# A change to a kernel

A Trainium2 kernel in raw Bass. Each change is traced through the code before it is run; then its result is given, and at the end why.

## The inputs

From the reference program:

~~~python
kernel_name = 'mk_xattn_ffn_d1_seqx_r8_32c9e2'
~~~

The reference program's inputs, by name, type and shape:

~~~text
x: float32 [8, 256, 128]
ctx_1024: float32 [8, 64, 128]
L0_xattn_Wq: float32 [128, 128]
L0_xattn_bq: float32 [128]
L0_xattn_Wk: float32 [128, 128]
L0_xattn_bk: float32 [128]
L0_xattn_Wv: float32 [128, 128]
L0_xattn_bv: float32 [128]
L0_xattn_Wo: float32 [128, 128]
L0_xattn_bo: float32 [128]
L0_ffn_norm1_w: float32 [128]
L0_ffn_norm2_w: float32 [128]
L0_ffn_Wq: float32 [128, 128]
L0_ffn_Wdkv: float32 [64, 128]
L0_ffn_Wuk: float32 [128, 64]
L0_ffn_Wuv: float32 [128, 64]
L0_ffn_Wo: float32 [128, 128]
L0_ffn_ln_g: float32 [64]
L0_ffn_ln_b: float32 [64]
L0_ffn_gate_w: float32 [4, 128]
L0_ffn_gate_b: float32 [4]
L0_ffn_W1: float32 [4, 512, 128]
L0_ffn_b1: float32 [4, 512]
L0_ffn_W2: float32 [4, 128, 512]
L0_ffn_b2: float32 [4, 128]
~~~

## The kernel

This version passes the check below. Parts that the changes do not touch are left out, as marked.

~~~python
from contextlib import ExitStack
import concourse.bass as bass
import numpy as np
from concourse import mybir
# ... lines 5 to 10 stand in the diff
P = 128
B, T, D = 8, 256, 128
S = 64
TT = T // P
NT = B * TT
PAIRS = B // 2
LN_EPS, RMS_EPS = 1e-5, 1e-6
# ... lines 18 to 21 left out
H, DH, L = 16, 8, 64
SCALE = float(DH) ** -0.5
SROWS = 4 * DH + 1
RING = 4
CHUNK = 2 * (T + P)
UNITS = H // 2
MAXU = 3 * H // 4
WQ, WQR, WDKV, WOF, N1, N2, ROPE = 0, 128, 256, 320, 448, 449, 450
WUK, WUKR, WUV, LNG, LNB = 962, 1090, 1218, 1346, 1347
# ... lines 31 to 40 stand in the diff
        def sem(name):
            return ctx.enter_context(nc.semaphore(name))
        PS = ctx.enter_context(nc.psum_tensor("PS", [P, 8, 512], F32))
        X = sb("X", [P, NT, D])
        XB = sb("XB", [P, NT, D])
        XN = sb("XN", [P, NT, D])
        w1 = sb("w1", [P, PACK1])
# ... lines 48 to 53 left out
        half = sb("half", [P, 2 * NT])
# ... lines 55 to 61 left out
        prod = sb("prod", [P, 4, 512])
# ... lines 63 to 71 left out
        w2 = sb("w2", [P, PACK2])
        ident = sb("ident", [P, P])
# ... lines 74 to 91 left out
        vst = sb("vst", [P, 2, TT, H, P])
# ... lines 93 to 98 left out
        attnT = sb("attnT", [P, T])
        EX = [PS[:, 2 * n:2 * n + 2, :].rearrange("p a b -> p (a b)") for n in range(2)]
        AV = PS[:, 6, :]
        def blocks(a, first):
            return bass.AP(a.tensor, a.offset + first, [list(a.ap[0]), [P * H // 2, 2 * TT], [P + DH, H // 2], [1, DH]])
        MISC = PS[:, 7, :]
        def tile_of(a, b, t=0, n=1):
# ... lines 106 to 128 stand in the diff
        prep_pe, hT_sb, q_tmp, q_sum, q_hi, q_ok = (sem(n) for n in (
            "prep_pe", "hT_sb", "q_tmp", "q_sum", "q_hi", "q_ok"))
        lat_sb, l_stats, l_aggr, l_eps, l_rstd, latn_ok, latT_sb = (sem(n) for n in (
            "lat_sb", "l_stats", "l_aggr", "l_eps", "l_rstd", "latn_ok", "latT_sb"))
        k_tmp, k_sum, k_hi, k_ok, v_sb = (sem(n) for n in ("k_tmp", "k_sum", "k_hi", "k_ok", "v_sb"))
# ... lines 134 to 141 stand in the diff
            "stats_a", "stats_b", "var_eps", "rstd_ok", "xn_ok", "xb_ok"))
        consts, bias_rows = sem("consts"), sem("bias_rows")
        fold_pe, fold_sb, kqv_pe, kqv_sb = sem("fold_pe"), sem("fold_sb"), sem("kqv_pe"), sem("kqv_sb")
        kdft_pe, kdft_sb, xdft_pe, prod_ok, cross_ok = (sem(n) for n in (
# ... lines 146 to 163 stand in the diff
        def settle(eng, b):
            if not isinstance(b, int):
                eng.sem_inc(settled, 1)
        def stack(sp, b, par):
            wait(sp, sc_pe, UNITS * (b - 1))
# ... lines 169 to 182 left out
        def _(sp):
            for c in range(4):
                sp.dma_start(X[:, 4 * c:4 * c + 4, :],
                             x[2 * c:2 * c + 2].rearrange("b (h p) d -> p (b h) d", p=P)).then_inc(x_in[c], 16)
            sp.dma_start(iv[:], inv).then_inc(iv_in, 16)
            sp.wait_ge(soft_ok, 1)
            for b in range(0, B, 2):
# ... lines 190 to 195 stand in the diff
                if has(i + 2):
# ... lines 197 to 207 stand in the diff
            act.activation(mneg[:, half, :], MISC[0:H // 2, 0:T], ACT.Copy, scale=-1.0).then_inc(m_neg, 1)
        def prep_act(act, b, u):
            if u == 3:
                act.wait_ge(prep_pe, 6 * b + 1)
                act.activation(hT[:], MISC[:, 0:T], ACT.Copy).then_inc(hT_sb, 1)
            if u == 5:
                act.wait_ge(prep_pe, 6 * b + 3)
                wait(act, latn_ok, TT * b)
                act.activation(lat[:].rearrange("p t l -> p (t l)"), MISC[:, 0:TT * L], ACT.Copy).then_inc(lat_sb, 1)
            if u == 6:
                act.wait_ge(prep_pe, 6 * b + 4)
                act.activation(latT[:], MISC[0:L, 0:T], ACT.Identity, bias=w2[0:L, LNB:LNB + 1],
                               scale=w2[0:L, LNG:LNG + 1]).then_inc(latT_sb, 1)
# ... lines 221 to 230 stand in the diff
            act.wait_ge(topk, 4)
            act.activation(work[:, 1, :], mean[:], ACT.Exp, bias=tot[:, 0:1]).then_inc(mean_exp, 1)
            act.wait_ge(soft_ok, 1)
            for b in range(1, B, 2):
                rows = soft[b:b + 1, 193:194]
# ... lines 236 to 239 left out
            for i, par in steps(act, -2, 8):
                for u in range(UNITS):
# ... lines 242 to 249 left out
                    if u == 1 and has(i + 1):
                        b = i + 1
                        act.wait_ge(prep_pe, 6 * b + 6)
                        wait(act, av_pe, UNITS * (b - 1))
                        act.activation(blocks(vst[:, 1 - par], 0),
                                       MISC[:, 0:T].rearrange("p (n h d) -> p n h d", n=2 * TT, h=H // 2),
                                       ACT.Copy).then_inc(v_sb, 1)
                    if has(i + 2):
# ... lines 258 to 272 stand in the diff
            settle(pool, n)
            for blocks in (p[:, 0:2 * T].rearrange("p (h q) -> p h q", h=2)[:, :, 0:P],
                           p[:, 2 * T:CHUNK].rearrange("p (h q) -> p h q", h=2)):
                pool.affine_select(out=blocks, in_=blocks, compare_op=ALU.is_ge, fill=0.0, base=0,
                                   pattern=[[0, 2], [1, P]], channel_multiplier=-1).then_inc(mask_ok, 1)
        @block.gpsimd
        def _(pool):
# ... lines 280 to 282 left out
            pool.affine_select(out=ident[:], in_=ident[:], compare_op=ALU.not_equal, fill=1.0, base=0,
                               pattern=[[-1, P]], channel_multiplier=1).then_inc(ids, 1)
            pool.affine_select(out=causal[:], in_=causal[:], compare_op=ALU.is_ge, fill=-1.0e30, base=0,
                               pattern=[[0, 4], [-1, P]], channel_multiplier=1).then_inc(ids, 1)
# ... lines 287 to 290 left out
            for c in range(4):
# ... lines 292 to 295 left out
                pool.tensor_tensor(rstd[:, 4 * c:4 * c + 4, 1:2], rstd[:, 4 * c:4 * c + 4, 0:1],
                                   half[:, 0:4].rearrange("p (a b) -> p a b", b=1), ALU.pow).then_inc(rstd_ok, 1)
            pool.wait_ge(w1_in, 16)
            for c in range(4):
# ... lines 300 to 306 stand in the diff
                    if u == 1 and has(i + 2):
                        b = i + 2
                        pool.wait_ge(a_aggr, TT * (b + 1))
                        wait(pool, hs_ok, TT * b)
                        settle(pool, b)
# ... lines 312 to 317 left out
                    if u == 5 and has(i + 2):
                        b = i + 2
                        pool.wait_ge(l_aggr, TT * (b + 1))
                        wait(pool, latn_ok, TT * b)
                        settle(pool, b)
# ... lines 323 to 338 stand in the diff
                pe.wait_ge(m_in[0], 16 * (b + 1))
            if u == 4:
                pe.wait_ge(m_in[1], 16 * (b + 1))
            wait(pe, exp_ok, n - 1)
# ... lines 343 to 345 left out
            for j in range(2):
                ins = pe.matmul(EX[u % 2][:, 2 * T + P * j:2 * T + P * j + P], ks[:, par, 2 * u + j, P:T],
# ... lines 348 to 363 left out
        def maxima(pe, b, par, v):
# ... lines 365 to 378 left out
            else:
# ... lines 380 to 383 left out
                ins = pe.matmul(bank, identb[:], causal[:].rearrange("p a b -> p (a b)"),
                                start=False, stop=True, skip_group_check=True)
            ins.then_inc(max_pe, 1)
        def turn_maxima(pe, b, par, half):
# ... lines 388 to 394 left out
            else:
                pe.wait_ge(m_neg, 2 * b + 1)
            for t in range(TT):
                ins = pe.transpose(MISC[0:H // 2, P * t:P * t + P], mx[:, par, t, 8 * half:8 * half + 8], ident[:])
            ins.then_inc(m_pe, 1)
# ... lines 400 to 407 stand in the diff
            if u == 4:
                pe.wait_ge(hT_sb, b + 1)
                pe.matmul(MISC[:, 0:T], w2[:, WQ:WQ + P], hT[:], start=True, stop=True)
                pe.matmul(MISC[:, T:2 * T], w2[:, WQR:WQR + P], hT[:], start=True, stop=True).then_inc(prep_pe, 1)
            if u == 5:
                pe.wait_ge(q_tmp, b + 1)
                for t in range(TT):
                    ins = pe.matmul(MISC[:, L * t:L * t + L], hT[:, P * t:P * t + P], w2[:, WDKV:WDKV + L],
                                    start=True, stop=True)
# ... lines 417 to 422 stand in the diff
                ins.then_inc(prep_pe, 1)
            if u == 7:
                pe.wait_ge(latT_sb, b + 1)
                wait(pe, m_neg, 2 * b - 1)
                pe.matmul(MISC[:, 0:T], w2[0:L, WUK:WUK + P], latT[:], start=True, stop=True)
# ... lines 428 to 430 left out
        def _(pe):
# ... lines 432 to 450 left out
            for par in range(2):
                for f in range(2):
                    for h in range(TT):
                        pe.wait_ge(xn_ok, NT)
                        ins = pe.matmul(PS[:, 2 * par + f, :].rearrange("p (a b) -> p a b", b=P),
# ... lines 456 to 468 left out
            for b in range(B):
                rows = slice(S * (b % 2), S * (b % 2) + S)
                for h in range(TT):
                    at = T * (b // 2 % 2) + P * h
                    ins = pe.matmul(PS[:, 2 * (b % 2) + b // 4, at:at + P], circ[rows, b // 2, P * h:P * h + P],
                                    kqv[rows, b // 2, 129:257], start=True, stop=True)
                ins.then_inc(x1_pe, 1)
            pe.wait_ge(ids, 4)
# ... lines 477 to 483 stand in the diff
                    if u >= 2 and has(i):
                        weigh(pe, i, par, u - 2)
                    if u < 2 and has(i - 1):
                        weigh(pe, i - 1, 1 - par, UNITS - 2 + u)
                    if u == 0 and has(i):
                        turn_maxima(pe, i, par, 1)
                    if u == 1 and has(i + 1):
                        b = i + 1
                        pe.wait_ge(k_tmp, b + 1)
                        wait(pe, m_neg, 2 * b)
                        for t in range(TT):
# ... lines 495 to 547 stand in the diff
                dve.tensor_scalar(XN[:, t, :], X[:, t, :], mv[:, t, 0:1], rstd[:, t, 1:2],
                                  ALU.subtract, ALU.mult).then_inc(xn_ok, 1)
        def rotate(dve, b, n, filled, tmp, total, high, done):
            dve.wait_ge(prep_pe, filled)
            dve.tensor_tensor(rope[:], MISC, w2[:, ROPE:ROPE + 512], ALU.mult).then_inc(tmp, 1)
# ... lines 553 to 593 left out
        def row_max(dve, b, par, v):
# ... lines 595 to 597 left out
            if r < 2:
                dve.tensor_reduce(mx[:, par, 1, 4 * g + 2 * r:4 * g + 2 * r + 2],
                                  bank.rearrange("p (h k) -> p h k", h=2), AX_X, ALU.max).then_inc(max_ok, 1)
# ... lines 601 to 606 stand in the diff
            dve.tensor_scalar(w2[:, WQ:WDKV + L], w2[:, WQ:WDKV + L], w2[:, N1:N1 + 1], None,
                              ALU.mult).then_inc(w2_ok, 1)
            dve.memset(ks[4 * DH:SROWS], 1.0).then_inc(w2_ok, 1)
            dve.memset(vst[:], 0.0).then_inc(vst_ok, 1)
# ... lines 611 to 671 left out
            dve.tensor_scalar(soft[:].rearrange("p (a b) -> p a b", a=2), work[:, 0:1, :].broadcast_to([B, 2, T]),
                              tot[:, 2:3], None, ALU.mult).then_inc(soft_ok, 1)
            dve.wait_ge(xb_ok, NT)
            for n in range(4):
                par, g = n % 2, n // 2
# ... lines 677 to 691 stand in the diff
                        dve.reciprocal(rec[:], AV[P // 2:P, :]).then_inc(rec_ok, 1)
                        dve.wait_ge(rec_ok, b + 1)
# ... lines 694 to 756 stand in the diff
    forth = np.concatenate([np.cos(w * np.outer(t, f)), np.cos(np.pi * t)[:, None],
                            -np.sin(w * np.outer(t, f[1:]))], 1)
    delay = (-t) % T
    back = np.concatenate([2 * np.cos(w * np.outer(f, delay)), np.cos(np.pi * delay)[None],
# ... lines 761 to 766 left out
def rotation():
    half = DH // 2
# ... lines 769 to 772 left out
def kernel(**inputs):
# ... lines 774 to 777 left out
    ff = lambda n: a["L0_ffn_" + n]
    ctx_t = a["ctx_1024"][:, ::-1, :].reshape(PAIRS, 2 * S, D).transpose(2, 0, 1).reshape(D, PAIRS * 2 * S)
    pack1 = np.concatenate([xa("Wk").T, xa("Wv").T, xa("Wq").T, xa("bq")[:, None], xa("Wo"), xa("bk")[:, None],
                            xa("bv")[:, None], ctx_t, np.broadcast_to(xa("bo"), (P, D))], 1)
    rows = np.arange(D).reshape(H, DH)
    by_feature, partner = rows.T.reshape(D), np.roll(rows, DH // 2, axis=1).T.reshape(D)
    low = np.concatenate([ff("Wuk")[by_feature].T, ff("Wuk")[partner].T, ff("Wuv").T, ff("ln_g")[:, None],
                          ff("ln_b")[:, None]], 1)
    low = np.concatenate([low, low])
    pack2 = np.concatenate([ff("Wq")[by_feature].T, ff("Wq")[partner].T, ff("Wdkv").T, ff("Wo").T,
# ... lines 788 to 804 stand in the diff
~~~

## The check

Each version is built for the chip and then run in the instruction-level simulator with its race detector on. The run must end, and the outputs must be finite and agree with the reference within bounds. A version can fail by a data race, a semaphore race, a deadlock, NaN or inf, wrong values, a read of memory that it has not written, or a refusal by the build. The simulator fills memory that was never written with NaN and refuses most reads of bytes that still belong to an earlier tile. The race detector takes semaphore waits and drains, with what follows from them, as order. Queue order serves between TensorE's matmuls and transposes, except in the row-tile case below; on another engine it does not order a compute instruction's write after an earlier compute instruction's read, whatever the distance. It also counts as data races, when nothing orders them, two engines on one PSUM bank and 32-partition quadrant, reads included; two matmuls from different row tiles of one tiling mode into one bank and quadrant; and two Pool instructions in which different Q7 cores both read or both write the same 16 partitions, the cores being counted from each operand's start partition. A wait on an engine's compute instruction covers its earlier compute instructions. Most reads of SBUF or PSUM bytes last written under another tensor's name are refused, padding included.

## Change 1, to the kernel above

~~~diff
--- before.py
+++ after.py
@@ -5,6 +5,7 @@
 F32 = mybir.dt.float32
 F16 = mybir.dt.float16
 BF16 = mybir.dt.bfloat16
+I32 = mybir.dt.int32
 ALU = mybir.AluOpType
 ACT = mybir.ActivationFunctionType
 AX_X = mybir.AxisListType.X
@@ -31,10 +32,16 @@
 PACK2 = 1348
 E, HID = 4, 512
 HK = HID // P
-GROUPS = NT // 4
-W1, W2, B1, GATE, GB, B2 = 0, 2048, 4096, 4112, 4116, 4120
-PACK3 = B2 + E * D
-def build(nc, x, pack1, dft_x, dft_k, inv, pack2, pack3, out):
+REGION = TT * B + 1
+SLOTS = NT + E - 1
+RING3 = 4
+ROW = 2 * D + 1
+NOWHERE = 2 * NT * P
+W1, W2, TOKEN = 0, 2048, 4096
+PACK3 = TOKEN + NT + 1
+GATE, N2ROW, GB, RANK, EDGE, SLOT, SLOTP, B1, B2 = 0, 512, 640, 644, 648, 712, 731, 750, 2798
+PACK4 = B2 + E * D
+def build(nc, x, pack1, dft_x, dft_k, inv, pack2, pack3, pack4, sorted_rows, out):
     with ExitStack() as ctx:
         def sb(name, shape, dt=F32):
             return ctx.enter_context(nc.sbuf_tensor(name, shape, dt))
@@ -106,23 +113,56 @@
             return a[:].rearrange("p n d -> p (n d)")[:, bass.ds(b * T + t * P, n * P)]
         settled = sem("settled")
         w3 = sb("w3", [P, PACK3])
-        y = vst[:, 1, 0].rearrange("p h c -> p (h c)").rearrange("p (t d) -> p t d", d=D)
-        yT = vst[:, 1, 1].rearrange("p h c -> p (h c)")
-        ssq = sb("ssq", [P, NT])
-        sqe = sb("sqe", [P, NT])
-        rr = sb("rr", [P, NT])
-        logit = sb("logit", [P, NT, E])
-        hit = sb("hit", [P, NT, E])
-        lead = sb("lead", [P, NT, 1])
-        rank = sb("rank", [P, NT, E])
-        ones = sb("ones", [1, P])
-        hid = vst[:, 0].rearrange("p a h c -> p (a h c)").rearrange("p (n k t) -> p n k t", n=2, k=HK)
-        tmp = sb("tmp", [P, 4, D])
-        acc = sb("acc", [P, 4, D])
-        w3_in, w3_ok, y_ok, yT_pe, yT_ok, gate_pe, gate_ok, rank_ok = (sem(n) for n in (
-            "w3_in", "w3_ok", "y_ok", "yT_pe", "yT_ok", "gate_pe", "gate_ok", "rank_ok"))
-        hid_pe, hid_ok, out_pe, tmp_ok, acc_ok, sum_ok = (sem(n) for n in (
-            "hid_pe", "hid_ok", "out_pe", "tmp_ok", "acc_ok", "sum_ok"))
+        w4 = sb("w4", [P, PACK4])
+        tri = sb("tri", [P, P], BF16)
+        onesb = sb("onesb", [P, P], BF16)
+        blank = sb("blank", [P, ROW])
+        rows = sb("rows", [P, 2, TT, ROW])
+        sq = sb("sq", [P, TT, P], BF16)
+        ssq = sb("ssq", [P, TT])
+        sqe = sb("sqe", [P, TT])
+        rr = sb("rr", [P, TT])
+        dot = sb("dot", [P, TT, E, D], BF16)
+        logit = sb("logit", [P, TT, E])
+        lead = sb("lead", [P, TT, 1])
+        tied = sb("tied", [P, TT, E])
+        hit = sb("hit", [P, TT, E], BF16)
+        cum = sb("cum", [P, E], BF16)
+        place = sb("place", [P, TT, E])
+        pos = sb("pos", [P, 2, TT], I32)
+        pad_at = sb("pad_at", [1, E], I32)
+        full = sb("full", [1, E, NT])
+        count = sb("count", [1, E])
+        ends = sb("ends", [1, E])
+        beyond = sb("beyond", [1, SLOTS, E])
+        skip = sb("skip", [1, SLOTS, E])
+        shift = sb("shift", [1, E])
+        base = sb("base", [1, SLOTS])
+        chosen = sb("chosen", [1, SLOTS])
+        slot_row = sb("slot_row", [1, SLOTS], I32)
+        slot_w = sb("slot_w", [1, SLOTS], I32)
+        slot_b = sb("slot_b", [1, SLOTS], I32)
+        late, used = vst[:].rearrange("p a t h c -> p (a t h c)"), 0
+        def view(*shape):
+            nonlocal used
+            n = int(np.prod(shape))
+            used += n
+            names = "abc"[:len(shape)]
+            dims = {c: m for c, m in zip(names, shape)}
+            return late[:, used - n:used].rearrange(f"p ({' '.join(names)}) -> p {' '.join(names)}", **dims)
+        srt = view(RING3, ROW)
+        yT, hb, hT3, res, fin = view(2, D), view(2, HID), view(2, HK, P), view(2, D), view(2, D)
+        where = sb("where", [P, 2], I32)
+        w3_in, w3_ok, w4_in, w4_ok, blank_ok = (sem(n) for n in ("w3_in", "w3_ok", "w4_in", "w4_ok", "blank_ok"))
+        ssq_ok, sqe_ok, rr_ok, xs_ok, rows_ok, logit_ok, choice, hit_ok, place_pe, place_ok, pos_ok, cum_ok = (
+            sem(n) for n in ("ssq_ok", "sqe_ok", "rr_ok", "xs_ok", "rows_ok", "logit_ok", "choice", "hit_ok",
+                             "place_pe", "place_ok", "pos_ok", "cum_ok"))
+        sent, pad_in = [sem("sent0"), sem("sent1")], sem("pad_in")
+        total_pe, table, slots_ok = sem("total_pe"), sem("table"), sem("slots_ok")
+        srt_in = [sem(f"srt_in{k}") for k in range(RING3)]
+        yT_pe, yT_sb, hid_pe, hb_ok, hT_pe, relu_ok, out_pe, res_ok, where_ok, fin_ok = (sem(n) for n in (
+            "yT_pe", "yT_sb", "hid_pe", "hb_ok", "hT_pe", "relu_ok", "out_pe", "res_ok", "where_ok", "fin_ok"))
+        put = [sem("put0"), sem("put1")]
         w2_in, ids, w2_ok = sem("w2_in"), sem("ids"), sem("w2_ok")
         a_stats, a_aggr, a_eps, a_rstd, hs_ok, xn1_ok = (sem(n) for n in (
             "a_stats", "a_aggr", "a_eps", "a_rstd", "hs_ok", "xn1_ok"))
@@ -134,8 +174,8 @@
         stack_in, m_in = sem("stack_in"), [sem("m_in0"), sem("m_in1")]
         max_pe, max_ok, m_pe, m_neg = sem("max_pe"), sem("max_ok"), sem("m_pe"), sem("m_neg")
         sc_pe, exp_ok, mask_ok, av_pe = sem("sc_pe"), sem("exp_ok"), sem("mask_ok"), sem("av_pe")
-        rec_ok, attn_ok, fin_pe, x2_ok, xs_ok, vst_ok = (sem(n) for n in (
-            "rec_ok", "attn_ok", "fin_pe", "x2_ok", "xs_ok", "vst_ok"))
+        rec_ok, attn_ok, fin_pe, x2_ok, vst_ok = (sem(n) for n in (
+            "rec_ok", "attn_ok", "fin_pe", "x2_ok", "vst_ok"))
         x_in = [sem(f"x_in{c}") for c in range(4)]
         w1_in, fx_in, fk_in, iv_in = sem("w1_in"), sem("fx_in"), sem("fk_in"), sem("iv_in")
         stats_a, stats_b, var_eps, rstd_ok, xn_ok, xb_ok = (sem(n) for n in (
@@ -146,18 +186,25 @@
             "kdft_pe", "kdft_sb", "xdft_pe", "prod_ok", "cross_ok"))
         mean_pe, topk, mean_exp_in, mean_exp, soft_ok, circ_in, x1_pe, x1_ok = (sem(n) for n in (
             "mean_pe", "topk", "mean_exp_in", "mean_exp", "soft_ok", "circ_in", "x1_pe", "x1_ok"))
-        stored = sem("stored")
         block = ctx.enter_context(nc.Block())
         def has(b):
             return not isinstance(b, int) or 0 <= b < B
         def steps(eng, first, last):
-            for i in range(first, 1):
+            for i in range(first, 2):
                 yield i, i % 2
-            with eng.Fori(1, 5, 2) as i:
-                yield i, 1
-                yield i + 1, 0
-            for i in range(5, last + 1):
+            with eng.Fori(1, 3) as pair:
+                yield 2 * pair, 0
+                yield 2 * pair + 1, 1
+            for i in range(6, last + 1):
                 yield i, i % 2
+        def slots(eng):
+            for k in range(RING3):
+                yield 0, k
+            with eng.Fori(1, SLOTS // RING3) as q:
+                for k in range(RING3):
+                    yield q, k
+            for k in range(SLOTS % RING3):
+                yield SLOTS // RING3, k
         def wait(eng, s, value):
             if not isinstance(value, int) or value > 0:
                 eng.wait_ge(s, value)
@@ -190,6 +237,10 @@
                 rows = soft[b:b + 1, 193:194]
                 src = bass.AP(rows.tensor, rows.offset, [list(rows.ap[0]), [1, S], [1, T]])
                 sp.dma_start(circ[0:S, b // 2, :], src).then_inc(circ_in, 16)
+            sp.wait_ge(blank_ok, 2)
+            for n in range(E - 1):
+                at = (REGION * E + n) * P
+                sp.dma_start(sorted_rows[at:at + P], blank[:]).then_inc(pad_in, 16)
             for i, par in steps(sp, -2, 8):
                 if has(i + 1):
                     m_row(sp, i + 1, 1 - par, 0)
@@ -197,11 +248,23 @@
                     stack(sp, i + 2, par)
                 if has(i + 1):
                     m_row(sp, i + 1, 1 - par, 1)
-            for g in range(GROUPS):
-                sp.wait_ge(sum_ok, g + 2)
-                sp.dma_start(out[2 * g:2 * g + 2].rearrange("b (h p) d -> p (b h) d", p=P),
-                             X[:, 4 * g:4 * g + 4, :]).then_inc(stored, 16)
-            sp.wait_ge(stored, 16 * GROUPS)
+            sp.wait_ge(slots_ok, 4)
+            for e in range(E):
+                at = sp.value_load(pad_at[0:1, e:e + 1], min_val=0, max_val=(REGION * E - 1) * P)
+                sp.dma_start(sorted_rows[bass.ds(at, P)], blank[:]).then_inc(pad_in, 16)
+            for n in range(2):
+                sp.wait_ge(sent[n], 16 * NT // 2)
+            sp.wait_ge(pad_in, 16 * (E + E - 1))
+            for q, k in slots(sp):
+                s = RING3 * q + k
+                at = sp.value_load(slot_row[0:1, bass.ds(s, 1)], min_val=0, max_val=(REGION * E + E - 2) * P)
+                if not isinstance(q, int) or q:
+                    sp.wait_ge(yT_pe, s - RING3 + 1)
+                    sp.wait_ge(res_ok, s - RING3 + 1)
+                    sp.wait_ge(where_ok, s - RING3 + 1)
+                sp.dma_start(srt[:, k, :], sorted_rows[bass.ds(at, P)]).then_inc(srt_in[k], 16)
+            for n in range(2):
+                sp.wait_ge(put[n], 16 * ((SLOTS + 1 - n) // 2))
         def negate(act, b, half):
             act.wait_ge(m_pe, 2 * b + half + 1)
             wait(act, m_in[half], 16 * b)
@@ -221,10 +284,11 @@
         @block.scalar
         def _(act):
             act.dma_start(w2[:], pack2).then_inc(w2_in, 16)
-            act.dma_start(w3[:], pack3).then_inc(w3_in, 16)
             act.dma_start(w1[:], pack1).then_inc(w1_in, 16)
             act.dma_start(fk[:], dft_k).then_inc(fk_in, 16)
             act.dma_start(fx[:], dft_x).then_inc(fx_in, 16)
+            act.dma_start(w3[:], pack3).then_inc(w3_in, 16)
+            act.dma_start(w4[:], bass.AP(pack4.tensor, pack4.offset, [[0, P], [1, PACK4]])).then_inc(w4_in, 16)
             for n in range(4):
                 act.wait_ge(kdft_pe, n + 1)
                 act.activation(kd[:, n, :], PS[:, 4 + n, :], ACT.Copy).then_inc(kdft_sb, 1)
@@ -258,15 +322,27 @@
                         prep_act(act, i + 2, u)
                     if u == 6 and has(i + 1):
                         negate(act, i + 1, 0)
-            for c in range(4):
-                act.wait_ge(yT_pe, c + 1)
-                act.activation(yT[:, 512 * c:512 * c + 512], PS[:, c, :], ACT.Copy).then_inc(yT_ok, 1)
-            with act.Fori(0, GROUPS) as g:
-                for e in range(E):
-                    for k in range(HK):
-                        act.wait_ge(hid_pe, 16 * g + HK * e + k + 1)
-                        act.activation(hid[:, e % 2, k, :], PS[:, k, :], ACT.Relu,
-                                       bias=w3[:, B1 + HK * e + k:B1 + HK * e + k + 1]).then_inc(hid_ok, 1)
+                    if u == 7 and has(i - 1):
+                        b = i - 1
+                        act.wait_ge(x2_ok, b + 1)
+                        wait(act, sqe_ok, b)
+                        for t in range(TT):
+                            act.activation(sq[:, t, :], tile_of(XN, b, t), ACT.Square,
+                                           accum_out=ssq[:, t:t + 1]).then_inc(ssq_ok, 1)
+            def features(s, par):
+                act.wait_ge(yT_pe, s + 1)
+                wait(act, hid_pe, s - 1)
+                act.activation(yT[:, par, :], PS[:, 0, 0:P], ACT.Copy).then_inc(yT_sb, 1)
+            features(0, 0)
+            features(1, 1)
+            for q, k in slots(act):
+                s, par = RING3 * q + k, k % 2
+                act.wait_ge(hT_pe, s + 1)
+                wait(act, out_pe, s - 1)
+                act.activation(hT3[:, par], PS[:, 3 + par, :].rearrange("p (a b) -> p a b", a=HK),
+                               ACT.Relu).then_inc(relu_ok, 1)
+                if not isinstance(s, int) or s + 2 < SLOTS:
+                    features(s + 2, par)
         def mask(pool, n, u):
             p = probs[:, u % RING, :]
             pool.wait_ge(exp_ok, n + 1)
@@ -300,7 +376,24 @@
                 pool.wait_ge(x_in[c], 16)
                 for t in range(4 * c, 4 * c + 4):
                     pool.tensor_tensor(XB[:, t, :], X[:, t, :], w1[:, BO:BO + D], ALU.add).then_inc(xb_ok, 1)
-            for i, par in steps(pool, -2, 8):
+            pool.memset(tri[:], 1.0).then_inc(w4_ok, 1)
+            pool.memset(onesb[:], 1.0).then_inc(w4_ok, 1)
+            for e in range(E):
+                pool.memset(cum[:, e:e + 1], float(REGION * e)).then_inc(w4_ok, 1)
+            pool.wait_ge(w4_ok, 1)
+            pool.affine_select(out=tri[:], in_=tri[:], compare_op=ALU.is_gt, fill=0.0, base=0,
+                               pattern=[[1, P]], channel_multiplier=-1).then_inc(w4_ok, 1)
+            pool.memset(blank[:, 0:2 * D], 0.0).then_inc(blank_ok, 1)
+            pool.wait_ge(w2_in, 16)
+            pool.wait_ge(w3_in, 16)
+            pool.tensor_copy(blank[:, 2 * D:ROW], w3[:, TOKEN + NT:TOKEN + NT + 1]).then_inc(blank_ok, 1)
+            pool.tensor_scalar(w3[:, W1:W1 + E * HID], w3[:, W1:W1 + E * HID], w2[:, N2:N2 + 1], None,
+                               ALU.mult).then_inc(w3_ok, 1)
+            pool.wait_ge(w4_in, 16)
+            gate = w4[:, GATE:GATE + E * D].rearrange("p (e d) -> p e d", e=E)
+            pool.tensor_tensor(gate, gate, w4[:, N2ROW:N2ROW + D].rearrange("p (e d) -> p e d", e=1).broadcast_to(
+                [P, E, D]), ALU.mult).then_inc(w4_ok, 1)
+            for i, par in steps(pool, -2, 9):
                 for u in range(UNITS):
                     if has(i):
                         mask(pool, UNITS * i + u, u)
@@ -323,16 +416,50 @@
                         pool.tensor_scalar(leps[:], lmv[:, :, 1], LN_EPS, None, ALU.add).then_inc(l_eps, 1)
                         pool.wait_ge(l_eps, b + 1)
                         pool.tensor_tensor(lrs[:], leps[:], half[:, 0:TT], ALU.pow).then_inc(l_rstd, 1)
-                    if u == 6 and has(i - 1):
-                        b = i - 1
+                    if u == 7 and has(i - 1):
+                        b, n = i - 1, 1 - par
                         pool.wait_ge(x2_ok, b + 1)
+                        wait(pool, sent[n], 16 * (b - n))
                         settle(pool, b)
-                        pool.tensor_tensor(tile_of(X, b, 0, TT), tile_of(X, b, 0, TT), tile_of(XN, b, 0, TT),
-                                           ALU.add).then_inc(xs_ok, 1)
-            pool.wait_ge(y_ok, 2)
-            pool.tensor_scalar(sqe[:], ssq[:], 1.0 / D, RMS_EPS, ALU.mult, ALU.add).then_inc(y_ok, 1)
-            pool.wait_ge(y_ok, 3)
-            pool.tensor_tensor(rr[:], sqe[:], half[:, 0:NT], ALU.pow).then_inc(y_ok, 1)
+                        for t in range(TT):
+                            pool.tensor_tensor(rows[:, n, t, D:2 * D], tile_of(X, b, t), tile_of(XN, b, t),
+                                               ALU.add).then_inc(xs_ok, 1)
+                        pool.tensor_copy(rows[:, n, :, 2 * D], w3[:, bass.ds(TT * b + TOKEN, TT)]).then_inc(xs_ok, 1)
+                        pool.wait_ge(ssq_ok, TT * b + TT)
+                        wait(pool, rr_ok, b)
+                        settle(pool, b)
+                        pool.tensor_scalar(sqe[:], ssq[:], 1.0 / D, RMS_EPS, ALU.mult, ALU.add).then_inc(sqe_ok, 1)
+                        pool.wait_ge(sqe_ok, b + 1)
+                        wait(pool, rows_ok, TT * b)
+                        settle(pool, b)
+                        pool.tensor_tensor(rr[:], sqe[:], half[:, 0:TT], ALU.pow).then_inc(rr_ok, 1)
+                    if u == 3 and has(i - 2):
+                        b = i - 2
+                        pool.wait_ge(pos_ok, b + 1)
+                        pool.wait_ge(xs_ok, (TT + 1) * (b + 1))
+                        settle(pool, b)
+                        for t in range(TT):
+                            pool.indirect_dma_start(sorted_rows, bass.IndirectOffsetOnAxis(ap=pos[:, par, t:t + 1], axis=0),
+                                                    rows[:, par, t, :], None).then_inc(sent[par], 16)
+            pool.wait_ge(slots_ok, 4)
+            def residual(q, k):
+                s, par = RING3 * q + k, k % 2
+                at = pool.value_load(slot_b[0:1, bass.ds(s, 1)], min_val=0, max_val=D * (E - 1))
+                pool.wait_ge(srt_in[k], 16 * (q + 1))
+                wait(pool, fin_ok, s - 1)
+                settle(pool, s)
+                pool.tensor_tensor(res[:, par, :], srt[:, k, D:2 * D], w4[:, bass.ds(at + B2, D)],
+                                   ALU.add).then_inc(res_ok, 1)
+            residual(0, 0)
+            for q, k in slots(pool):
+                s, par = RING3 * q + k, k % 2
+                if not isinstance(s, int) or s + 1 < SLOTS:
+                    residual(q + (k + 1) // RING3, (k + 1) % RING3)
+                pool.wait_ge(fin_ok, s + 1)
+                settle(pool, s)
+                pool.indirect_dma_start(out.rearrange("b t d -> (b t) d"),
+                                        bass.IndirectOffsetOnAxis(ap=where[:, par:par + 1], axis=0), fin[:, par, :],
+                                        None, bounds_check=NT * P - 1, oob_is_err=False).then_inc(put[par], 16)
         def scores(pe, b, par, u):
             n = UNITS * b + u
             if u == 0:
@@ -400,8 +527,10 @@
         def prep_pe_step(pe, b, u):
             if u == 3:
                 pe.wait_ge(hs_ok, TT * (b + 1))
-                wait(pe, v_sb, b)
-                wait(pe, x2_ok, b - 2)
+                if has(b - 4):
+                    pe.wait_ge(place_ok, b - 3)
+                else:
+                    wait(pe, v_sb, b)
                 for t in range(TT):
                     ins = pe.transpose(MISC[:, P * t:P * t + P], hs[:, t, :], ident[:])
                 ins.then_inc(prep_pe, 1)
@@ -417,6 +546,7 @@
                 ins.then_inc(prep_pe, 1)
             if u == 6:
                 pe.wait_ge(latn_ok, TT * (b + 1))
+                wait(pe, x2_ok, b - 2)
                 settle(pe, b)
                 for t in range(TT):
                     ins = pe.transpose(MISC[0:L, P * t:P * t + P], latn[:, t, :], ident[:])
@@ -477,7 +607,9 @@
             pe.wait_ge(vst_ok, 3)
             pe.wait_ge(w2_ok, 3)
             pe.wait_ge(x1_ok, 4)
-            for i, par in steps(pe, -2, 8):
+            pe.wait_ge(w4_ok, 3 + E + 1)
+            pe.wait_ge(w3_ok, 1)
+            for i, par in steps(pe, -2, 9):
                 for u in range(UNITS):
                     if has(i):
                         scores(pe, i, par, u)
@@ -495,53 +627,77 @@
                             ins = pe.matmul(MISC[:, P * t:P * t + P], latT[:, P * t:P * t + P], w2[0:L, WUV:WUV + P],
                                             start=True, stop=True)
                         ins.then_inc(prep_pe, 1)
-                    if u == 3 and has(i - 1):
-                        b = i - 1
-                        pe.wait_ge(attn_ok, 2 * b + 2)
+                    if u == 2 and has(i - 2):
+                        b = i - 2
+                        pe.wait_ge(hit_ok, b + 1)
+                        wait(pe, cum_ok, TT * b)
                         if has(i + 1):
-                            pe.wait_ge(v_sb, b + 3)
+                            pe.wait_ge(v_sb, b + 4)
                         elif has(i):
-                            pe.wait_ge(m_neg, 2 * b + 4)
+                            pe.wait_ge(m_neg, 2 * b + 6)
                         else:
-                            pe.wait_ge(x2_ok, b)
+                            pe.wait_ge(x2_ok, b + 1)
+                        settle(pe, b)
                         for t in range(TT):
-                            ins = pe.matmul(MISC[:, P * t:P * t + P], attnT[:, P * t:P * t + P],
-                                            w2[:, WOF:WOF + P], start=True, stop=True)
-                        ins.then_inc(fin_pe, 1)
+                            o = MISC[:, E * t:E * t + E]
+                            pe.matmul(o, tri[:], hit[:, t, :], start=True, stop=False)
+                            for before in range(t):
+                                pe.matmul(o, onesb[:], hit[:, before, :], start=False, stop=False)
+                            ins = pe.matmul(o, onesb[:], cum[:], start=False, stop=True)
+                        ins.then_inc(place_pe, 1)
                     if has(i + 2):
                         prep_pe_step(pe, i + 2, u)
                     if u >= 2 and has(i + 1):
                         maxima(pe, i + 1, 1 - par, 2 * (u - 2))
                         maxima(pe, i + 1, 1 - par, 2 * (u - 2) + 1)
+                    if u == 5 and has(i - 1):
+                        b = i - 1
+                        pe.wait_ge(attn_ok, 2 * b + 2)
+                        if has(i + 2):
+                            pe.wait_ge(lat_sb, b + 4)
+                        elif has(i - 2):
+                            pe.wait_ge(place_ok, b)
+                        for t in range(TT):
+                            ins = pe.matmul(MISC[:, P * t:P * t + P], attnT[:, P * t:P * t + P],
+                                            w2[:, WOF:WOF + P], start=True, stop=True)
+                        ins.then_inc(fin_pe, 1)
                     if u == 6 and has(i + 1):
                         turn_maxima(pe, i + 1, 1 - par, 0)
-            pe.wait_ge(y_ok, 5)
-            for c in range(4):
-                for t in range(4):
-                    ins = pe.transpose(PS[:, c, P * t:P * t + P], y[:, 4 * c + t, :], ident[:])
-                ins.then_inc(yT_pe, 1)
-            pe.wait_ge(w3_ok, 3)
-            pe.wait_ge(yT_ok, 4)
-            for t in range(NT):
-                ins = pe.matmul(PS[:, 6, E * t:E * t + E], yT[:, P * t:P * t + P], w3[:, GATE:GATE + E],
-                                start=True, stop=True)
-            ins.then_inc(gate_pe, 1)
-            with pe.Fori(0, GROUPS) as g:
-                for e in range(E):
-                    for k in range(HK):
-                        at = W1 + HID * e + P * k
-                        pe.wait_ge(hid_ok, 16 * g + HK * e + k) if k == 0 and e else None
-                        pe.matmul(PS[:, k, :], w3[:, at:at + P], yT[:, bass.ds(512 * g, 512)], start=True,
-                                  stop=True).then_inc(hid_pe, 1)
-                    pe.wait_ge(hid_ok, 16 * g + HK * e + HK)
-                    pe.wait_ge(tmp_ok, E * g + e + 1)
-                    for t in range(4):
-                        o = PS[:, 4 + e % 2, P * t:P * t + P]
-                        for k in range(HK):
-                            at = W2 + D * (HK * e + k)
-                            pe.matmul(o, hid[:, e % 2, k, P * t:P * t + P], w3[:, at:at + D], start=(k == 0), stop=False)
-                        ins = pe.matmul(o, ones[:], w3[0:1, B2 + D * e:B2 + D * e + D], start=False, stop=True)
-                    ins.then_inc(out_pe, 1)
+            pe.wait_ge(cum_ok, TT * B)
+            pe.matmul(MISC[:, 0:E], onesb[:], cum[:], start=True, stop=True).then_inc(total_pe, 1)
+            def turn_rows(q, k):
+                s = RING3 * q + k
+                pe.wait_ge(srt_in[k], 16 * (q + 1))
+                wait(pe, yT_sb, s)
+                pe.transpose(PS[:, 0, 0:P], srt[:, k, 0:D], ident[:]).then_inc(yT_pe, 1)
+            def hidden(s, par):
+                at = pe.value_load(slot_w[0:1, bass.ds(s, 1)], min_val=0, max_val=HID * (E - 1))
+                pe.wait_ge(yT_sb, s + 1)
+                wait(pe, hb_ok, s - 1)
+                pe.matmul(PS[:, 1 + par, :], yT[:, par, :], w3[:, bass.ds(at + W1, HID)], start=True,
+                          stop=True).then_inc(hid_pe, 1)
+            pe.wait_ge(slots_ok, 4)
+            turn_rows(0, 0)
+            turn_rows(0, 1)
+            hidden(0, 0)
+            for q, k in slots(pe):
+                s, par = RING3 * q + k, k % 2
+                pe.wait_ge(hb_ok, s + 1)
+                wait(pe, relu_ok, s - 1)
+                for c in range(HK):
+                    ins = pe.transpose(PS[:, 3 + par, P * c:P * c + P], hb[:, par, P * c:P * c + P], ident[:])
+                ins.then_inc(hT_pe, 1)
+                if not isinstance(s, int) or s + 2 < SLOTS:
+                    turn_rows(q + (k + 2) // RING3, (k + 2) % RING3)
+                if not isinstance(s, int) or s + 1 < SLOTS:
+                    hidden(s + 1, 1 - par)
+                at = pe.value_load(slot_w[0:1, bass.ds(s, 1)], min_val=0, max_val=HID * (E - 1))
+                pe.wait_ge(relu_ok, s + 1)
+                wait(pe, fin_ok, s - 1)
+                for c in range(HK):
+                    ins = pe.matmul(PS[:, 5 + par, 0:D], hT3[:, par, c], w3[:, bass.ds(at + (W2 + D * c), D)],
+                                    start=(c == 0), stop=(c == HK - 1))
+                ins.then_inc(out_pe, 1)
         def norm(dve, c):
             dve.wait_ge(rstd_ok, c + 1)
             for t in range(4 * c, 4 * c + 4):
@@ -601,6 +757,45 @@
             else:
                 dve.tensor_reduce(mx[:, par, 0, 4 * g:4 * g + 4],
                                   bank.rearrange("p (h k) -> p h k", h=4), AX_X, ALU.max).then_inc(max_ok, 1)
+        def score(dve, b, par):
+            dve.wait_ge(rr_ok, b + 1)
+            wait(dve, sent[par], 16 * (b - par))
+            for t in range(TT):
+                dve.tensor_scalar(rows[:, par, t, 0:D], tile_of(XN, b, t), rr[:, t:t + 1], None,
+                                  ALU.mult).then_inc(rows_ok, 1)
+            dve.wait_ge(rows_ok, TT * b + TT)
+            for t in range(TT):
+                for e in range(E):
+                    dve.scalar_tensor_tensor(out=dot[:, t, e], in0=rows[:, par, t, 0:D], scalar=1.0,
+                                             in1=w4[:, GATE + D * e:GATE + D * e + D], op0=ALU.mult, op1=ALU.mult,
+                                             accum_out=logit[:, t, e:e + 1]).then_inc(logit_ok, 1)
+        def choose(dve, b):
+            row = lambda at: w4[:, at:at + E].rearrange("p (t e) -> p t e", t=1).broadcast_to([P, TT, E])
+            dve.wait_ge(logit_ok, TT * E * (b + 1))
+            dve.tensor_tensor(logit[:], logit[:], row(GB), ALU.add).then_inc(choice, 1)
+            dve.wait_ge(choice, 5 * b + 1)
+            dve.tensor_reduce(lead[:], logit[:], AX_X, ALU.max).then_inc(choice, 1)
+            dve.wait_ge(choice, 5 * b + 2)
+            dve.tensor_tensor(tied[:], logit[:], lead[:].broadcast_to([P, TT, E]), ALU.is_equal).then_inc(choice, 1)
+            dve.wait_ge(choice, 5 * b + 3)
+            dve.tensor_tensor(tied[:], tied[:], row(RANK), ALU.mult).then_inc(choice, 1)
+            dve.wait_ge(choice, 5 * b + 4)
+            dve.tensor_reduce(lead[:], tied[:], AX_X, ALU.max).then_inc(choice, 1)
+            dve.wait_ge(choice, 5 * b + 5)
+            wait(dve, cum_ok, TT * b)
+            dve.tensor_tensor(hit[:], row(RANK), lead[:].broadcast_to([P, TT, E]), ALU.is_equal).then_inc(hit_ok, 1)
+        def rank(dve, b, par):
+            dve.wait_ge(place_pe, b + 1)
+            dve.tensor_tensor(place[:], MISC[:, 0:TT * E].rearrange("p (t e) -> p t e", t=TT), hit[:],
+                              ALU.mult).then_inc(place_ok, 1)
+            dve.wait_ge(hit_ok, b + 1)
+            for t in range(TT):
+                wait(dve, cum_ok, TT * b + t)
+                dve.tensor_tensor(cum[:], cum[:], hit[:, t, :], ALU.add).then_inc(cum_ok, 1)
+            dve.wait_ge(place_ok, b + 1)
+            with nc.allow_low_precision(reason="row numbers are whole"):
+                dve.tensor_reduce(pos[:, par, :].rearrange("p (t e) -> p t e", e=1), place[:], AX_X,
+                                  ALU.add).then_inc(pos_ok, 1)
         @block.vector
         def _(dve):
             dve.wait_ge(w2_in, 16)
@@ -677,15 +872,22 @@
                 dve.wait_ge(x1_pe, 4 * g + 3 + par)
                 dve.tensor_tensor(tiles(X, par, g), PS[:, 2 * par + g, :].rearrange("p (a d) -> p a d", d=T),
                                   tiles(XB, par, g), ALU.add).then_inc(x1_ok, 1)
-            dve.wait_ge(w3_in, 16)
-            for a, n in ((W1, E * HID), (GATE, E)):
-                dve.tensor_scalar(w3[:, a:a + n], w3[:, a:a + n], w2[:, N2:N2 + 1], None, ALU.mult).then_inc(w3_ok, 1)
-            dve.memset(ones[:], 1.0).then_inc(w3_ok, 1)
+            dve.wait_ge(w4_ok, 3 + E + 1)
             dve.wait_ge(x1_ok, 4)
-            for i, par in steps(dve, -2, 8):
+            for i, par in steps(dve, -2, 9):
                 for u in range(UNITS):
+                    if u == 6 and has(i - 1):
+                        b = i - 1
+                        dve.wait_ge(fin_pe, b + 1)
+                        dve.wait_ge(xn1_ok, TT * (b + 1))
+                        dve.tensor_tensor(tile_of(XN, b, 0, TT), MISC[:, 0:T], tile_of(XN, b, 0, TT),
+                                          ALU.add).then_inc(x2_ok, 1)
                     if has(i + 2):
                         prep_dve(dve, i + 2, u)
+                    if u == 0 and has(i - 2):
+                        score(dve, i - 2, par)
+                    if u == 1 and has(i - 2):
+                        choose(dve, i - 2)
                     if u == 1 and has(i - 1):
                         b = i - 1
                         dve.wait_ge(av_pe, UNITS * (b + 1))
@@ -694,63 +896,60 @@
                         for n in range(2):
                             dve.tensor_tensor(attnT[64 * n:64 * n + 64, :], AV[0:P // 2, T * n:T * n + T],
                                               rec[:, T * n:T * n + T], ALU.mult).then_inc(attn_ok, 1)
-                    if u == 3 and has(i - 1):
-                        b = i - 1
-                        dve.wait_ge(fin_pe, b + 1)
-                        dve.wait_ge(xn1_ok, TT * (b + 1))
-                        dve.tensor_tensor(tile_of(XN, b, 0, TT), MISC[:, 0:T], tile_of(XN, b, 0, TT),
-                                          ALU.add).then_inc(x2_ok, 1)
+                    if u == 2 and has(i - 2):
+                        rank(dve, i - 2, par)
                     if u >= 2 and has(i + 1):
                         row_max(dve, i + 1, 1 - par, 2 * (u - 2))
                         row_max(dve, i + 1, 1 - par, 2 * (u - 2) + 1)
-            dve.wait_ge(x2_ok, B)
-            dve.tensor_tensor(y[:], XN[:], XN[:], ALU.mult).then_inc(y_ok, 1)
-            dve.wait_ge(y_ok, 1)
-            dve.tensor_reduce(ssq[:], y[:], AX_X, ALU.add).then_inc(y_ok, 1)
-            dve.wait_ge(y_ok, 4)
-            dve.tensor_tensor(y[:], XN[:], rr[:].rearrange("p (t d) -> p t d", d=1).broadcast_to([P, NT, D]),
-                              ALU.mult).then_inc(y_ok, 1)
-            dve.wait_ge(gate_pe, 1)
-            dve.tensor_tensor(logit[:], PS[:, 6, 0:NT * E].rearrange("p (t e) -> p t e", e=E),
-                              w3[:, GB:GB + E].rearrange("p (t e) -> p t e", t=1).broadcast_to([P, NT, E]),
-                              ALU.add).then_inc(gate_ok, 1)
-            dve.wait_ge(gate_ok, 1)
-            dve.tensor_reduce(lead[:], logit[:], AX_X, ALU.max).then_inc(gate_ok, 1)
-            dve.wait_ge(gate_ok, 2)
-            dve.tensor_tensor(hit[:], logit[:], lead[:].broadcast_to([P, NT, E]), ALU.is_equal).then_inc(gate_ok, 1)
-            for e in range(E):
-                dve.memset(rank[:, :, e:e + 1], float(E - e)).then_inc(rank_ok, 1)
-            dve.wait_ge(gate_ok, 3)
-            dve.wait_ge(rank_ok, E)
-            dve.tensor_tensor(logit[:], hit[:], rank[:], ALU.mult).then_inc(gate_ok, 1)
-            dve.wait_ge(gate_ok, 4)
-            dve.tensor_reduce(lead[:], logit[:], AX_X, ALU.max).then_inc(gate_ok, 1)
-            dve.wait_ge(gate_ok, 5)
-            dve.tensor_tensor(hit[:], rank[:], lead[:].broadcast_to([P, NT, E]), ALU.is_equal).then_inc(gate_ok, 1)
-            dve.wait_ge(gate_ok, 6)
-            dve.wait_ge(xs_ok, B)
-            dve.sem_inc(tmp_ok, 2)
-            dve.sem_inc(sum_ok, 1)
-            with dve.Fori(0, GROUPS) as g:
-                for e in range(E):
-                    dve.wait_ge(out_pe, E * g + e + 1)
-                    if e:
-                        dve.wait_ge(acc_ok, E * g + e)
-                    dst = tmp if e else acc
-                    if e == 0:
-                        dve.wait_ge(sum_ok, g + 1)
-                    dve.tensor_tensor(dst[:], PS[:, 4 + e % 2, :].rearrange("p (t d) -> p t d", d=D),
-                                      hit[:].rearrange("p t e -> p (t e)")[:, bass.ds(16 * g, 16)].rearrange(
-                                          "p (t e) -> p t e", e=E)[:, :, e:e + 1].broadcast_to([P, 4, D]),
-                                      ALU.mult).then_inc(tmp_ok, 1)
-                    dve.wait_ge(tmp_ok, E * g + e + 3)
-                    if e:
-                        dve.tensor_tensor(acc[:], acc[:], tmp[:], ALU.add).then_inc(acc_ok, 1)
-                    else:
-                        dve.sem_inc(acc_ok, 1)
-                dve.wait_ge(acc_ok, E * g + E)
-                dve.tensor_tensor(tile_of(X, 2 * g, 0, 4), tile_of(X, 2 * g, 0, 4),
-                                  acc[:].rearrange("p t d -> p (t d)"), ALU.add).then_inc(sum_ok, 1)
+            dve.wait_ge(total_pe, 1)
+            flat_of = lambda a: a.rearrange("p (e n) -> p e n", n=1)
+            edges = w4[0:1, EDGE:EDGE + E * NT].rearrange("p (e n) -> p e n", e=E)
+            dve.tensor_tensor(full[:], flat_of(MISC[0:1, 0:E]).broadcast_to([1, E, NT]), edges,
+                              ALU.is_gt).then_inc(table, 1)
+            dve.tensor_copy(pad_at[:], MISC[0:1, 0:E]).then_inc(slots_ok, 1)
+            dve.wait_ge(table, 1)
+            dve.tensor_reduce(flat_of(count[:]), full[:], AX_X, ALU.add).then_inc(table, 1)
+            dve.wait_ge(table, 2)
+            dve.tensor_scalar(shift[:], count[:], -1.0, float(REGION), ALU.mult, ALU.add).then_inc(table, 1)
+            dve.tensor_copy(ends[:, 0:1], count[:, 0:1]).then_inc(table, 1)
+            for e in range(1, E):
+                dve.wait_ge(table, 3 + e)
+                dve.tensor_tensor(ends[:, e:e + 1], ends[:, e - 1:e], count[:, e:e + 1], ALU.add).then_inc(table, 1)
+            dve.wait_ge(table, 3 + E)
+            slot = w4[0:1, SLOT:SLOT + SLOTS]
+            across = lambda a: a.rearrange("p (n e) -> p n e", n=1).broadcast_to([1, SLOTS, E])
+            dve.tensor_tensor(beyond[:], slot.rearrange("p (n e) -> p n e", e=1).broadcast_to([1, SLOTS, E]),
+                              across(ends[:]), ALU.is_ge).then_inc(table, 1)
+            dve.wait_ge(table, 4 + E)
+            dve.tensor_tensor(skip[:], beyond[:], across(shift[:]), ALU.mult).then_inc(table, 1)
+            dve.tensor_reduce(chosen[:].rearrange("p (n e) -> p n e", e=1), beyond[:, :, 0:E - 1], AX_X,
+                              ALU.add).then_inc(table, 1)
+            dve.wait_ge(table, 5 + E)
+            dve.tensor_reduce(base[:].rearrange("p (n e) -> p n e", e=1), skip[:], AX_X, ALU.add).then_inc(table, 1)
+            dve.wait_ge(table, 6 + E)
+            dve.tensor_scalar(slot_w[:], chosen[:], float(HID), None, ALU.mult).then_inc(slots_ok, 1)
+            dve.tensor_scalar(slot_b[:], chosen[:], float(D), None, ALU.mult).then_inc(slots_ok, 1)
+            dve.wait_ge(table, 7 + E)
+            dve.scalar_tensor_tensor(out=slot_row[:], in0=base[:], scalar=float(P), in1=w4[0:1, SLOTP:SLOTP + SLOTS],
+                                     op0=ALU.mult, op1=ALU.add).then_inc(slots_ok, 1)
+            def bias(s, par):
+                at = dve.value_load(slot_w[0:1, bass.ds(s, 1)], min_val=0, max_val=HID * (E - 1))
+                dve.wait_ge(hid_pe, s + 1)
+                wait(dve, hT_pe, s - 1)
+                dve.tensor_tensor(hb[:, par, :], PS[:, 1 + par, :], w4[:, bass.ds(at + B1, HID)],
+                                  ALU.add).then_inc(hb_ok, 1)
+            dve.wait_ge(slots_ok, 4)
+            bias(0, 0)
+            for q, k in slots(dve):
+                s, par = RING3 * q + k, k % 2
+                if not isinstance(s, int) or s + 1 < SLOTS:
+                    bias(s + 1, 1 - par)
+                dve.wait_ge(srt_in[k], 16 * (q + 1))
+                wait(dve, put[par], 32 * q + 16 * (k // 2))
+                dve.tensor_copy(where[:, par:par + 1], srt[:, k, 2 * D:ROW]).then_inc(where_ok, 1)
+                dve.wait_ge(out_pe, s + 1)
+                dve.wait_ge(res_ok, s + 1)
+                dve.tensor_tensor(fin[:, par, :], PS[:, 5 + par, 0:D], res[:, par, :], ALU.add).then_inc(fin_ok, 1)
 def fourier():
     t, f = np.arange(T), np.arange(T // 2)
     w = 2 * np.pi / T
@@ -788,17 +987,21 @@
                             ff("norm1_w")[:, None], ff("norm2_w")[:, None], *rotation(), low], 1)
     w1 = ff("W1").transpose(2, 0, 1).reshape(D, E * HID)
     w2 = ff("W2").transpose(2, 0, 1).reshape(HK, P, E, D).transpose(1, 2, 0, 3).reshape(P, E * HK * D)
-    b1 = ff("b1").reshape(E * HK, P).T
-    b2 = np.broadcast_to(ff("b2").reshape(1, E * D), (P, E * D))
-    pack3 = np.concatenate([w1, w2, b1, ff("gate_w").T, np.broadcast_to(ff("gate_b"), (P, E)), b2], 1)
+    tokens = (P * np.arange(NT)[None] + np.arange(P)[:, None]).astype(np.float32)
+    pack3 = np.concatenate([w1, w2, tokens, NOWHERE + np.arange(P, dtype=np.float32)[:, None]], 1)
+    edges = P * (REGION * np.arange(E)[:, None] + np.arange(NT)[None])
+    constants = [E - np.arange(E), edges.ravel(), np.arange(SLOTS), P * np.arange(SLOTS)]
+    pack4 = np.concatenate([ff("gate_w").ravel(), ff("norm2_w"), ff("gate_b"),
+                            *(c.astype(np.float32) for c in constants), ff("b1").ravel(), ff("b2").ravel()])[None]
     dft_x, dft_k, inv = fourier()
     arrays = {"x": a["x"], "pack1": pack1, "dft_x": dft_x, "dft_k": dft_k, "inv": inv, "pack2": pack2,
-              "pack3": pack3}
+              "pack3": pack3, "pack4": pack4}
     arrays = {k: np.ascontiguousarray(v) for k, v in arrays.items()}
     nc = bacc.Bacc("TRN2", target_bir_lowering=False, num_devices=1)
     aps = {k: nc.dram_tensor(k, v.shape, mybir.dt.from_np(v.dtype), kind="ExternalInput").ap()
            for k, v in arrays.items()}
     out = nc.dram_tensor("out", (B, T, D), F32, kind="ExternalOutput").ap()
-    build(nc, out=out, **aps)
+    sorted_rows = nc.dram_tensor("sorted_rows", ((REGION * E + E - 1) * P, ROW), F32, kind="Internal").ap()
+    build(nc, sorted_rows=sorted_rows, out=out, **aps)
     res = run_bass_kernel_spmd(nc, [arrays], core_ids=[0])
     return res.results[0]["out"]
~~~

### Trace

1. The diff in order.
 - Constants: `I32`, `REGION`=17, `SLOTS`=19, `ROW`=257, packs 3 and 4 and their offsets.
 - Tensors: dense FFN buffers go. Routing buffers, `w4`, `tri`, `onesb`, `blank`, `rows` and views of `vst` come.
 - Semaphores: a new set; `stored` goes.
 - `steps` peels to 2 and loops 2..5; `slots` is new.
 - SP: pads, dynamic loads of `srt`, final `put` waits.
 - ACT: DMA order, `ssq`, `features`, relu.
 - Pool: constants, `rows`, scatter, `residual`, output scatter.
 - PE: MISC (bank 7) order, `place`, FFN on banks 0 to 6.
 - DVE: `score`, `choose`, `rank`, tables, `bias`, `fin`.
 - Host: packs and the DRAM tensor `sorted_rows`.

2. Layouts. `w4` offsets are 0, 512, 640, 644, 648, 712, 731, 750, 2798. The widths 512, 128, 4, 4, 64, 19, 19, 2048, 512 meet them in `pack4`'s order. `pack3` is 2048+2048+16+1=4113=`PACK3`. Views take 1028+256+1024+1024+256+256=3844 of the 8192 floats of `vst`, under its own name. SBUF grows about 15 KiB per partition; other allocations are left out, so no total can be formed.

3. `steps` yields -2..1, then pair 1,2 gives 2,3,4,5, then 6 onward. Inside the loop `has` is always true; i-2 is 0..3 and i+2 is 4..7, so that holds.

4. MISC order on PE at step i: u0 maxima turn, u1 V, u2 place, u3 hT, u4 q, u5 latent then `fin_pe`, u6 latn then maxima turn, u7 k. Does each overwrite wait for its reader? Place b=i-2 waits `v_sb` b+4=i+2, the V of batch i+1. At i=7 it waits `m_neg` 2i+2=16. At i=8 it waits `x2_ok` 7, and at i=9, 8.
 - u3 waits `place_ok` b-3=i-1, or `v_sb` where no place ran.
 - `fin` waits `lat_sb` b+4=i+3; at i=6 it waits `place_ok` 5, at i=8, 7.
 - u6 waits `x2_ok` b-2=i, which is batch i-1.
 These close. The waits of `turn_maxima` for half 0 are left out (the branch lines are unseen), but they stand unchanged, and batch i-1 is still the last x2 before it.

5. Can the move of x2 to u6 deadlock? PE u6 needs `x2_ok`; DVE at u6 issues it first, waiting for `fin_pe` from PE u5. PE u5 needs `attn_ok` (DVE u1), `lat_sb` (ACT u5) and `q_tmp`. The step of `q_tmp` in `prep_dve` is left out; PE makes q at u4 and wants it at u5. Row maxima of u5 are issued by PE before fin. No printed cycle.

6. Squares, i-1=b. ACT waits `x2_ok` b+1 and `sqe_ok` b; Pool waits `ssq_ok` 2b+2, then `rr_ok` b before rewriting `sqe`, and `rows_ok` 2b before `rr`. DVE `score` waits `rr_ok` b+1 one step later. Pool's xs gives three increments per batch, matched by `(TT + 1) * (b + 1)`.

7. Scatter buffers. Each parity sends 32 per batch; `16 * (b - par)` at b=2 is 32, at b=7 (par 1) 96=3·32. Both writers of `rows[:, par]` wait it, and `pos[:, par]` is rewritten later on DVE. The DMA waits `pos_ok` b+1, which comes after `rows_ok` on DVE. Pool u3 waits for DVE u2, which waits for PE u2, which waits for DVE u1: forward only.

8. Choice. `choice` rises 5 per batch with waits 5b+1..5b+5. `hit` waits `cum_ok` 2b; PE's reads of hit and cum end at `place_pe`, on which `rank` waits before changing `cum`. bf16 `cum` is at most 51+16=67, exact. `tri` keeps col>row, so place is 128·17e + the earlier count, in fp32 PSUM. Each group's start clears the bank's written bits, but the preceding t group is finished, so the Trainium skill's PSUM rule on zero regions does no harm.

9. Tables. `table`: full 1, count 2, shift and ends0 4, ends 5,6,7; wait 7. beyond 8; skip 9, chosen 10, base 11; waits 8, 9, 10, 11. `slots_ok` gets pad_at, slot_w, slot_b, slot_row =4. Tiles per expert is a ceiling; the sum lies in 16..19. An empty slot lands at 68+(slot-total), at most 70, and rows 68..70 are prefilled by blank. Region e's partial tile is filled by the pad from its end, at most row (67+1)·128. SP waits sent 128 each, and `pad_in` 112=7·16, before reading. Every read row is written.

10. Do pad and scatter collide in DRAM? The pad begins at the region's final count, scatters lie below it; rows are disjoint by address, also for `out`, where tokens are unique and blanks at 4096 and up exceed 2047. Whether the detector widens an indirect write to the whole tensor is not shown, a remaining risk.

11. FFN ring, slots 0, 5 and 18. SP reload of s waits `yT_pe`, `res_ok`, `where_ok` s-3, the users of slot s-4.
 - `yT[par]`: ACT waits `hid_pe` s-1. Bank 0: PE waits `yT_sb` s.
 - Banks 1,2: `hb_ok` s-1; `hb`: `hT_pe` s-1. Banks 3,4: `relu_ok` s-1; `hT3`: `out_pe` s-1. Banks 5,6: `fin_ok` s-1.
 - `res`: `fin_ok` s-1; `where`, `fin`: put count 32q+16(k//2), at s=5 32=2·16, at s=18 144=9·16.
 Final waits are 160 and 144 for 10 and 9 puts. The tail is k=0..2 at q=4.

12. Progress. PE at s: hT(s) needs bias(s), done in DVE's trip s-1; turn_rows(s+2) needs the load of s+2, freed by where(s-2); hidden(s+1) needs features(s+1), issued by ACT in trip s-1; out(s) needs relu(s). DVE bias(s+1) needs hidden(s+1), then out(s). Pool residual(s+1) needs fin(s-1). At s=0 the prologue supplies features 0,1 and bias 0. No cycle.

13. First use of `vst` bytes and banks: `slots_ok` follows `total_pe`, hence all AV reads; exp reads precede the AV matmuls. `blank`, `w3` and gate are each waited (`blank_ok` 2, `w3_ok` 1, `w4_ok` 8=3+4+1). Pool touches no PSUM, and DVE ops take at most one PSUM tensor input. Weights: `at+W2+D*c` with at=512e equals W2+D·(4e+c), matching the host layout. Values: XN·rr feeds both gate and W1 scaled by norm2, and X+XN+b2 is added back once.

14. Weighing: no printed step gives a fault. The riskiest new access is the reordered MISC bank, above all fin over the latent, closed by `pe.wait_ge(lat_sb, b + 4)`. What remains is the unseen prep order, space, and how indirect DRAM writes are judged. The forecast is a pass.

Verdict before the run: it passes the check (chance of passing: 80 in 100).

### Result

The version passed the check.

## Why change 1 passed

A near version failed with a data race:

~~~text
RaceCondition: Single-core race (core 0)
WRITE(dot) without proper synchronization with prior op WRITE(dot) which is DVE instruction #222, but this WRITE is only synchronized with DVE instructions through #221.
[cut]
~~~

From that version to this one:

~~~diff
--- before.py
+++ after.py
@@ -123,5 +123,5 @@
         sqe = sb("sqe", [P, TT])
         rr = sb("rr", [P, TT])
-        dot = sb("dot", [P, P], BF16)
+        dot = sb("dot", [P, TT, E, D], BF16)
         logit = sb("logit", [P, TT, E])
         lead = sb("lead", [P, TT, 1])
@@ -767,5 +767,5 @@
             for t in range(TT):
                 for e in range(E):
-                    dve.scalar_tensor_tensor(out=dot[:], in0=rows[:, par, t, 0:D], scalar=1.0,
+                    dve.scalar_tensor_tensor(out=dot[:, t, e], in0=rows[:, par, t, 0:D], scalar=1.0,
                                              in1=w4[:, GATE + D * e:GATE + D * e + D], op0=ALU.mult, op1=ALU.mult,
                                              accum_out=logit[:, t, e:e + 1]).then_inc(logit_ok, 1)
~~~

The easiest place to break is the discarded product of the gate scores. `score` issues eight `scalar_tensor_tensor` instructions per batch (`TT` 2 times `E` 4) with no wait between them. Each must write an elementwise output, although only `accum_out=logit[:, t, e:e + 1]` is used.

`out=dot[:, t, e]`, with `dot` declared `[P, TT, E, D]`, gives each of the eight its own bytes. The next batch reuses those bytes, but `choose` first runs `dve.wait_ge(logit_ok, TT * E * (b + 1))` on the same queue. That waits for all eight.

The near version used one `[P, P]` scratch and `out=dot[:]`. Its message reports a `WRITE(dot)` against the earlier `WRITE(dot)` of DVE instruction #222, while the later one is synchronized only through #221. The pair is likely two neighbouring score instructions.

The deciding rule comes from the message: the checker does not take DVE issue order as ordering two writes to the same bytes. No printed line reads `dot`, so the overlap would likely spoil no value on a chip (not run).

The trace in hindsight. The forecast rested on steps 4, 7, 9, 11 and 12, whose recounted values hold: `place_ok` 5 at i=6, table waits up to 11, 112 for `pad_in`, 144 for `put` at s=18. The trace missed the place the near version exposes: no step examines the eight writes of `dot`. Step 8 begins with `choice` and does not mention the `logit_ok` wait that orders reuse between batches.

Steps 4 and 5 rested partly on left-out lines, the `turn_maxima` branch and `prep_dve`. The pass settles those doubts for the simulator, along with the space doubt of step 2 and the indirect DRAM doubt of step 10.

To carry over. When a VectorE loop without waits is added for its `accum_out`, check that the discarded elementwise outputs also have separate bytes, and that a completion wait stands before those bytes are reused.
